# Pairwise embedding interactions of 39 fields followed by a dense tower

A Trainium2 kernel in raw Bass, and a series of changes to it. Each change is traced through the code, then its result is given.

The kernel handles 512 samples in 16 blocks of 32. The Pool queue gathers embedding rows into three slots of `gathered`; the vector engine splits them into three bf16 parts and transposes them, and the tensor engine spreads them into field pairs whose products are weighted and summed in PSUM. The scalar and vector engines evacuate the field columns and the transposed sums from PSUM as high and low halves, and the sync queue copies `columns` into the block-diagonal `diag` that the dot products read. After every four blocks the second layer and the tower run on `w1_sb`, `wt1_sb`, `wt2_sb` and `wt3_sb`, interleaved with later blocks except for the last four. The tensor, scalar and vector engines each run a static list made by `orders()` from time steps, with 7 steps to a block, and semaphore counts order everything between queues.

## The inputs

The reference program's inputs, by name, type and shape:

~~~text
dense_ctx: float32 [512, 16]
ids: int32 [512, 39]
tbl_0: float32 [1000, 16]
tbl_1: float32 [125000, 16]
tbl_2: float32 [1000, 16]
tbl_3: float32 [125000, 16]
tbl_4: float32 [12500, 16]
tbl_5: float32 [1000, 16]
tbl_6: float32 [125000, 16]
tbl_7: float32 [12500, 16]
tbl_8: float32 [1250, 16]
tbl_9: float32 [12500, 16]
tbl_10: float32 [125000, 16]
tbl_11: float32 [125000, 16]
tbl_12: float32 [12500, 16]
tbl_13: float32 [125000, 16]
tbl_14: float32 [1000, 16]
tbl_15: float32 [12500, 16]
tbl_16: float32 [1250, 16]
tbl_17: float32 [12500, 16]
tbl_18: float32 [1250, 16]
tbl_19: float32 [125000, 16]
tbl_20: float32 [1250, 16]
tbl_21: float32 [125000, 16]
tbl_22: float32 [125000, 16]
tbl_23: float32 [12500, 16]
tbl_24: float32 [125000, 16]
tbl_25: float32 [1250, 16]
tbl_26: float32 [1000, 16]
tbl_27: float32 [12500, 16]
tbl_28: float32 [125000, 16]
tbl_29: float32 [1250, 16]
tbl_30: float32 [125000, 16]
tbl_31: float32 [12500, 16]
tbl_32: float32 [1250, 16]
tbl_33: float32 [1250, 16]
tbl_34: float32 [1250, 16]
tbl_35: float32 [1000, 16]
tbl_36: float32 [1000, 16]
tbl_37: float32 [1000, 16]
tbl_38: float32 [125000, 16]
W_top1: float32 [272, 512]
b_top1: float32 [512]
W_top2: float32 [512, 256]
b_top2: float32 [256]
W_top3: float32 [256, 1]
L0_rec_W0: float32 [1, 1521, 128]
L0_rec_W1: float32 [1, 4992, 128]
~~~

## The kernel

This version passes the check below.

~~~python
from contextlib import ExitStack
import numpy as np
import concourse.bass as bass
from concourse import mybir
ALU = mybir.AluOpType
ACT = mybir.ActivationFunctionType
F32 = mybir.dt.float32
F32R = mybir.dt.float32r
BF16 = mybir.dt.bfloat16
I32 = mybir.dt.int32
U32 = mybir.dt.uint32
P = 128
FIELDS = 39
DIM = 16
BATCH = 512
BLOCK = 32
QUARTER = 10
BLOCKS = BATCH // BLOCK
GROUP = 128
GROUPS = BATCH // GROUP
COLS = BLOCK * DIM
SUB = P // DIM
SUBS = BLOCK // SUB
WIDE = FIELDS + 1
TILES = 6
LEFT = FIELDS * (FIELDS + 1) // 2 - TILES * P
QUAD = 32
H1, H2 = 512, 256
def first_of_pair():
    return [p % FIELDS for p in range(P)]
def pair_tiles():
    first = first_of_pair()
    room = {i: TILES * first.count(i) for i in range(FIELDS)}
    partners = {i: [i] if i >= LEFT else [] for i in range(FIELDS)}
    need = {i: room[i] - len(partners[i]) for i in range(FIELDS)}
    open_fields = list(range(FIELDS))
    while open_fields:
        open_fields.sort(key=lambda i: (need[i], i))
        v = open_fields.pop(0)
        wins = need[v]
        for n, w in enumerate(open_fields):
            if n < wins:
                partners[v].append(w)
            else:
                partners[w].append(v)
                need[w] -= 1
        assert 0 <= wins <= len(open_fields)
    assert all(len(partners[i]) == room[i] for i in range(FIELDS))
    tiles = []
    for _ in range(TILES):
        tiles.append([partners[i].pop() for i in first])
    return tiles
def part_row(field, part):
    return QUAD * (field // QUARTER) + part * QUARTER + field % QUARTER
def selections():
    sel = np.zeros((P, TILES + 1, P), np.float32)
    back = np.zeros((P, WIDE), np.float32)
    tiles = [first_of_pair(), *pair_tiles()]
    for n, fields in enumerate(tiles):
        for p, i in enumerate(fields):
            for part in range(3):
                sel[part_row(i, part), n, p] = 1
    for i in range(FIELDS):
        for part in range(3):
            back[part_row(i, part), i] = 1
    return sel, back
def pair_rows():
    first, none = first_of_pair(), FIELDS * FIELDS
    ij = np.full((TILES + 1, P), none)
    ji = np.full((TILES + 1, P), none)
    for t, second in enumerate(pair_tiles()):
        for p, (i, j) in enumerate(zip(first, second)):
            ij[t, p] = i * FIELDS + j
            if i != j:
                ji[t, p] = j * FIELDS + i
    for n in range(3):
        for i in range(LEFT):
            ij[TILES, FIELDS * n + i] = i * FIELDS + i
    return ij, ji
NMLP = 4
STEPS = TILES + 1
TENSOR = dict(first=-3.51, second=(-3.43, -3.32, -3.09, -2.19, -1.71, -0.56),
              tile=(-0.0, 1.0, 2.0, 3.0, 4.0, 6.0), sum_squares=5.68, columns=-0.86, x1=8.68,
              dot=(10.74, 10.9, 11.77, 12.05))
SCALAR = dict(first=-2.73, high=(-1.73, -1.71, -0.8, -0.66, 4.2, 4.84), squares=2.8, sums=6.9, columns=0.41,
              x1=10.57, dot=(12.12, 12.27, 13.05, 13.06))
VECTOR = dict(product=(-4.16, -4.1, -3.16, -1.71, -1.14, -0.22), low=(-2.36, -1.86, -1.18, -0.66, 2.03, 3.28),
              squares=2.5, split=(-6.51, -6.31, -5.53, -5.32, -5.15), columns=0.72, x1=8.88)
GROUP_TENSOR = (dict(layer2=6.22, rate=2.58, tower=(23.18, 26.7, 31.41)),
                dict(layer2=6.11, rate=2.84, tower=(24.45, 27.61, 30.02)),
                dict(layer2=6.49, rate=2.72, tower=(22.71, 30.79, 31.9)))
GROUP_SCALAR = ((23.33, 26.23, 29.15, 32.32), (22.1, 26.57, 28.3, 32.76), (21.63, 26.88, 32.35, 75.59))
GROUP_VECTOR = (23.59, 23.68, 25.09)
def orders(tensor=TENSOR, scalar=SCALAR, vector=VECTOR, group_tensor=GROUP_TENSOR, group_scalar=GROUP_SCALAR,
           group_vector=GROUP_VECTOR):
    pe, act, dve = [], [], []
    for k in range(BLOCKS):
        for items, table in ((pe, tensor), (act, scalar), (dve, vector)):
            for name, steps in table.items():
                if isinstance(steps, float):
                    items.append((STEPS * k + steps, (name, k)))
                else:
                    items.extend((STEPS * k + step, (name, k, n)) for n, step in enumerate(steps))
    for g in range(GROUPS - 1):
        end = STEPS * (GROUP // BLOCK) * (g + 1)
        when = group_tensor[g]
        pe.extend((end + when["layer2"] + i / when["rate"], ("layer2", g, i)) for i in range(FIELDS))
        pe.extend((end + step, ("tower", g, n + 1)) for n, step in enumerate(when["tower"]))
        act.extend((end + step, ("tower", g, n)) for n, step in enumerate(group_scalar[g]))
        dve.append((end + group_vector[g], ("h1", g)))
    return [[what for _, what in sorted(items, key=lambda x: x[0])] for items in (pe, act, dve)]
def build(nc, table, ids, w0_ij, w0_ji, w1, sel, back, ident, dense, wt1, bt1, wt2, bt2, wt3, out):
    ctx = ExitStack()
    with ctx:
        def sb(name, shape, dt=F32):
            return ctx.enter_context(nc.sbuf_tensor(name, shape, dt))
        def bank(name, shape=(P, COLS), dt=F32):
            return ctx.enter_context(nc.psum_tensor(name, list(shape), dt))
        def sem(name):
            return ctx.enter_context(nc.semaphore(name))
        NPROD, NPART, NGATHER, NTURN = 5, 7, 3, 3
        pe_order, act_order, dve_order = orders()
        ids_sb = sb("ids_sb", [P, BLOCKS + 1, QUARTER], I32)
        rows = sb("rows", [P, BLOCKS, QUARTER], I32)
        gathered = sb("gathered", [P, NGATHER, QUARTER, DIM])
        rest = sb("rest", [P, QUARTER, DIM])
        parts = sb("parts", [P, 2, DIM // 2, QUAD, 2], BF16)
        turned = sb("turned", [P, NTURN, COLS], BF16)
        sel_f = sb("sel_f", [P, TILES + 1, P])
        sel_sb = sb("sel_sb", [P, TILES + 1, P], BF16)
        back_f = sb("back_f", [P, WIDE])
        back_sb = sb("back_sb", [P, WIDE], BF16)
        ident_f = sb("ident_f", [P, P])
        w0a = sb("w0a", [P, TILES + 1, P])
        w0b = sb("w0b", [P, TILES + 1, P])
        w0_hi = sb("w0_hi", [P, TILES + 1, P], F32R)
        w0_lo = sb("w0_lo", [P, TILES, P], F32R)
        first = sb("first", [P, 2, COLS])
        prod = sb("prod", [P, NPROD, COLS])
        prod_hi = sb("prod_hi", [P, NPART, COLS], F32R)
        prod_lo = sb("prod_lo", [P, NPART, COLS], F32R)
        square = sb("square", [P, 2, COLS])
        square_parts = sb("square_parts", [P, 2, COLS], F32R)
        x1 = sb("x1", [P, COLS])
        turned_hi = sb("turned_hi", [P, 2, SUBS, P], F32R)
        turned_lo = sb("turned_lo", [P, 2, SUBS, P], F32R)
        columns = sb("columns", [P, 2, SUBS, 2, WIDE], F32R)
        diag = sb("diag", [P, 2, SUBS, 2, SUB * WIDE], F32R)
        dots = sb("dots", [P, 2, WIDE, GROUP])
        w1_sb = sb("w1_sb", [P, FIELDS, P])
        dense_sb = sb("dense_sb", [P, GROUPS, DIM])
        dense_t = sb("dense_t", [DIM, BATCH])
        wt1_sb = sb("wt1_sb", [P, 2, H1])
        wtd_sb = sb("wtd_sb", [DIM, H1])
        wt2_sb = sb("wt2_sb", [P, H1 // P, H2])
        wt3_sb = sb("wt3_sb", [P, H2 // P])
        bt1_sb = sb("bt1_sb", [P, H1 // P])
        bt2_sb = sb("bt2_sb", [P, H2 // P])
        z2 = sb("z2", [P, GROUP])
        h1_dense = sb("h1_dense", [P, H1 // P, GROUP * (GROUPS - 1)])
        h1 = sb("h1", [P, H1 // P, GROUP])
        h2 = sb("h2", [P, H2 // P, GROUP])
        y = sb("y", [1, BATCH])
        copies = [bank(f"copies{i}") for i in range(3)]
        sums = [bank(f"sums{i}") for i in range(2)]
        ring = [bank(f"ring{i}") for i in range(2)]
        tower = bank("tower")
        dense_banks = [*sums, tower, sums[0]]
        h1_banks = [*copies, sums[0]]
        h2_banks = [sums[1], ring[0]]
        y_bank = ring[1]
        ids_in = sem("ids_in")
        sel_in = sem("sel_in")
        w0_in = sem("w0_in")
        w1_in = sem("w1_in")
        dense_in = sem("dense_in")
        tower_in = sem("tower_in")
        block_in = [sem(f"block_in{i}") for i in range(NGATHER)]
        diag_in = [sem(f"diag_in{i}") for i in range(2)]
        stored = sem("stored")
        ready = sem("ready")
        missing = sem("missing")
        zeroed = sem("zeroed")
        rows_ready = sem("rows_ready")
        dense_full = sem("dense_full")
        dense_stored = sem("dense_stored")
        rest_step = sem("rest_step")
        parts_ready = sem("parts_ready")
        turned_ready = sem("turned_ready")
        copied = sem("copied")
        first_ready = sem("first_ready")
        prod_ready = sem("prod_ready")
        hi_ready = sem("hi_ready")
        lo_ready = sem("lo_ready")
        tile_used = sem("tile_used")
        squared = sem("squared")
        square_hi = sem("square_hi")
        square_ready = sem("square_ready")
        square_used = sem("square_used")
        sums_stored = sem("sums_stored")
        ring_full = sem("ring_full")
        ring_drained = sem("ring_drained")
        ring_low = sem("ring_low")
        tower_full = sem("tower_full")
        tower_drained = sem("tower_drained")
        h1_summed = sem("h1_summed")
        last_h1_full = sem("last_h1_full")
        last_h1 = sem("last_h1")
        last_h2_full = sem("last_h2_full")
        last_h2 = [sem(f"last_h2_{n}") for n in range(H2 // P)]
        last_y_full = sem("last_y_full")
        last_y = sem("last_y")
        copy_order = [x for x in pe_order if x[0] in ("first", "second")]
        copy_no = {what: n for n, what in enumerate(copy_order)}
        ring_order = [("dense", 0)] + [x for x in pe_order if x[0] in ("columns", "x1", "dot")]
        ring_no = {what: n for n, what in enumerate(ring_order)}
        low_no = {what: n for n, what in enumerate(x for x in ring_order if x[0] in ("columns", "x1"))}
        def by_sub(of):
            return of[:, 0:SUBS * WIDE].rearrange("p (s i) -> p s i", i=WIDE)
        block = ctx.enter_context(nc.Block())
        @block.sync
        def _(sp):
            sp.dma_start(ids_sb[:], ids).then_inc(ids_in, 16)
            sp.dma_start(sel_f[:], sel).then_inc(sel_in, 16)
            sp.dma_start(back_f[:], back).then_inc(sel_in, 16)
            sp.dma_start(ident_f[:], ident).then_inc(sel_in, 16)
            sp.dma_start(w0a[:], w0_ij).then_inc(w0_in, 16)
            sp.dma_start(w0b[:], w0_ji).then_inc(w0_in, 16)
            sp.dma_start(dense_sb[:], dense.rearrange("(g b) d -> b g d", b=GROUP)).then_inc(dense_in, 16)
            sp.dma_start(wtd_sb[:], wt1[2 * P:2 * P + DIM, :]).then_inc(dense_in, 16)
            sp.dma_start(bt1_sb[:], bt1).then_inc(dense_in, 16)
            def load_weights(k):
                if k == 0:
                    sp.dma_start(wt1_sb[:], wt1[0:2 * P, :].rearrange("(k p) n -> p k n", p=P)).then_inc(tower_in, 16)
                if k == 1:
                    half = FIELDS // 2
                    by_field = w1.rearrange("(i j) h -> j i h", i=FIELDS)
                    sp.dma_start(w1_sb[:, 0:half, :], by_field[:, 0:half, :]).then_inc(w1_in, 16)
                    sp.dma_start(w1_sb[:, half:FIELDS, :], by_field[:, half:FIELDS, :]).then_inc(w1_in, 16)
                if k == 2:
                    sp.dma_start(wt2_sb[:], wt2.rearrange("(k p) n -> p k n", p=P)).then_inc(tower_in, 16)
                    sp.dma_start(wt3_sb[:], wt3).then_inc(tower_in, 16)
                    sp.dma_start(bt2_sb[:], bt2).then_inc(tower_in, 16)
            sp.wait_ge(zeroed, 3)
            for k in range(BLOCKS):
                sp.wait_ge(ring_low, low_no["columns", k] + 1)
                if k >= 2:
                    sp.wait_ge(ring_full, ring_no["dot", k - 2, SUBS - 1] + 1)
                for b in range(SUB):
                    sp.dma_start(diag[DIM * b:DIM * b + DIM, k % 2, :, :, WIDE * b:WIDE * b + WIDE].bitcast(F32),
                                 columns[DIM * b:DIM * b + DIM, k % 2, :, :, :].bitcast(F32))\
                        .then_inc(diag_in[k % 2], 16)
                load_weights(k)
            sp.wait_ge(last_y, 1)
            sp.dma_start(out.rearrange("b o -> o b"), y[:]).then_inc(stored, 16)
            sp.wait_ge(stored, 16)
        @block.gpsimd
        def _(pool):
            pool.memset(gathered[3 * QUAD:P, :, QUARTER - 1, :], 0.0).then_inc(missing, 1)
            pool.wait_ge(rows_ready, 1)
            for k in range(BLOCKS):
                if k >= NGATHER:
                    pool.wait_ge(parts_ready, k - NGATHER + 1)
                for q in range(QUARTER):
                    if k >= 2 and q % 2 == 0:
                        pool.wait_ge(prod_ready, TILES * (k - 2) + q // 2 + 1)
                    n = P if 3 * QUARTER + q < FIELDS else 3 * QUAD
                    pool.indirect_dma_start(
                        gathered[0:n, k % NGATHER, q, :], None, table,
                        bass.IndirectOffsetOnAxis(ap=rows[0:n, k, q:q + 1], axis=0)).then_inc(block_in[k % NGATHER], 16)
        @block.vector
        def _(dve):
            dve.wait_ge(ids_in, 16)
            nc.vector.tensor_tensor(rows[:], ids_sb[:, 0:BLOCKS, :],
                                    ids_sb[:, BLOCKS:BLOCKS + 1, :].broadcast_to([P, BLOCKS, QUARTER]),
                                    ALU.add).then_inc(rows_ready, 1)
            nc.vector.memset(parts[:, :, :, 3 * QUARTER:QUAD, :], 0.0).then_inc(ready, 1)
            dve.wait_ge(sel_in, 48)
            nc.vector.tensor_copy(sel_sb[:], sel_f[:]).then_inc(ready, 1)
            nc.vector.tensor_copy(back_sb[:], back_f[:]).then_inc(ready, 1)
            dve.wait_ge(w0_in, 32)
            nc.vector.tensor_tensor(w0a[:], w0a[:], w0b[:], ALU.add).then_inc(ready, 1)
            dve.wait_ge(ready, 4)
            nc.vector.tensor_copy(w0_hi[:], w0a[:]).then_inc(ready, 1)
            dve.wait_ge(ready, 5)
            nc.vector.tensor_tensor(w0_lo[:], w0a[:, 0:TILES, :], w0_hi[:, 0:TILES, :], ALU.subtract).then_inc(ready, 1)
            nc.vector.tensor_tensor(w0_hi[QUAD:2 * QUAD, TILES, :], w0a[QUAD:2 * QUAD, TILES, :],
                                    w0_hi[QUAD:2 * QUAD, TILES, :], ALU.subtract).then_inc(ready, 1)
            nc.vector.memset(diag[:].bitcast(F32), 0.0).then_inc(zeroed, 1)
            nc.vector.memset(columns[:, :, :, 0, FIELDS:WIDE].bitcast(F32), 1.0).then_inc(zeroed, 1)
            nc.vector.memset(columns[:, :, :, 1, FIELDS:WIDE].bitcast(F32), 0.0).then_inc(zeroed, 1)
            def split(k, step):
                g = gathered[:, k % NGATHER, :, :].rearrange("p q (e t) -> p e q t", t=2)
                r = rest[:].rearrange("p q (e t) -> p e q t", t=2)
                high, middle, low = (parts[:, k % 2, :, QUARTER * n:QUARTER * n + QUARTER, :] for n in range(3))
                if step == 0:
                    dve.wait_ge(block_in[k % NGATHER], 16 * QUARTER * (k // NGATHER + 1))
                    if k == 0:
                        dve.wait_ge(missing, 1)
                    if k >= 2:
                        dve.wait_ge(turned_ready, k - 1)
                    nc.vector.tensor_copy(high, g).then_inc(rest_step, 1)
                if step == 1:
                    dve.wait_ge(rest_step, 3 * k + 1)
                    nc.vector.tensor_tensor(r, g, high, ALU.subtract).then_inc(rest_step, 1)
                if step == 2:
                    dve.wait_ge(rest_step, 3 * k + 2)
                    nc.vector.tensor_copy(middle, r).then_inc(rest_step, 1)
                if step == 3:
                    dve.wait_ge(rest_step, 3 * k + 3)
                    nc.vector.tensor_tensor(low, r, middle, ALU.subtract).then_inc(parts_ready, 1)
                if step == 4:
                    dve.wait_ge(parts_ready, k + 1)
                    if k >= NTURN:
                        was = k - NTURN
                        dve.wait_ge(copied, copy_no["second", was, TILES - 1] + 1)
                        dve.wait_ge(ring_full, ring_no["columns", was] + 1)
                    nc.vector.transpose(turned[:, k % NTURN, :].bitcast(U32).rearrange("p (b e) -> p e b", b=BLOCK),
                                        parts[:, k % 2, :, :, :].rearrange("p e r t -> p e (r t)").bitcast(U32))\
                        .then_inc(turned_ready, 1)
            def product(k, t):
                m = TILES * k + t
                n = copy_no["second", k, t]
                dve.wait_ge(first_ready, k + 1)
                dve.wait_ge(copied, n + 1)
                if m >= NPROD:
                    dve.wait_ge(lo_ready, m - NPROD + 1)
                nc.vector.tensor_tensor(prod[:, m % NPROD, :], first[:, k % 2, :], copies[n % 3][:], ALU.mult)\
                    .then_inc(prod_ready, 1)
            def low(k, t):
                m = TILES * k + t
                dve.wait_ge(hi_ready, m + 1)
                if m >= NPART:
                    dve.wait_ge(tile_used, m - NPART + 1)
                nc.vector.tensor_tensor(prod_lo[:, m % NPART, :], prod[:, m % NPROD, :],
                                        prod_hi[:, m % NPART, :], ALU.subtract).then_inc(lo_ready, 1)
            def square_low(k):
                dve.wait_ge(square_hi, k + 1)
                half = square_parts[64:P, k % 2, :]
                nc.vector.tensor_tensor(half, square[64:P, k % 2, :], half, ALU.subtract).then_inc(square_ready, 1)
            def columns_low(k):
                n = ring_no["columns", k]
                dve.wait_ge(ring_drained, n + 1)
                if k >= 2:
                    dve.wait_ge(diag_in[k % 2], 16 * SUB * (k // 2))
                nc.vector.tensor_tensor(columns[:, k % 2, :, 1, 0:FIELDS], by_sub(ring[n % 2])[:, :, 0:FIELDS],
                                        columns[:, k % 2, :, 0, 0:FIELDS], ALU.subtract).then_inc(ring_low, 1)
            def h1_sum(g):
                dve.wait_ge(tower_full, NMLP * g + 2)
                if g == 0:
                    dve.wait_ge(dense_stored, H1 // P)
                nc.vector.tensor_tensor(h1[:], tower[:].rearrange("p (n b) -> p n b", b=GROUP),
                                        h1_dense[:, :, GROUP * g:GROUP * g + GROUP], ALU.add).then_inc(h1_summed, 1)
            def turned_low(k):
                n = ring_no["x1", k]
                dve.wait_ge(ring_drained, n + 1)
                if k >= 2:
                    dve.wait_ge(ring_full, ring_no["dot", k - 2, SUBS - 1] + 1)
                nc.vector.tensor_tensor(turned_lo[:, k % 2, :, :], ring[n % 2][:].rearrange("p (s h) -> p s h", h=P),
                                        turned_hi[:, k % 2, :, :], ALU.subtract).then_inc(ring_low, 1)
            for what in dve_order:
                {"split": split, "columns": columns_low, "product": product, "low": low,
                 "squares": square_low, "x1": turned_low, "h1": h1_sum}[what[0]](*what[1:])
            dve.wait_ge(tower_in, 16 * 4)
            dve.wait_ge(last_h2_full, 2)
            nc.vector.tensor_scalar(h2[:, 1, :], h2_banks[1][:, 0:GROUP], bt2_sb[:, 1:2], 0.0,
                                    ALU.add, ALU.max).then_inc(last_h2[1], 1)
        @block.scalar
        def _(act):
            def store_columns(k):
                n = ring_no["columns", k]
                act.wait_ge(ring_full, n + 1)
                if k >= 2:
                    act.wait_ge(diag_in[k % 2], 16 * SUB * (k // 2))
                nc.scalar.copy(columns[:, k % 2, :, 0, 0:FIELDS], by_sub(ring[n % 2])[:, :, 0:FIELDS])\
                    .then_inc(ring_drained, 1)
            def store_first(k):
                n = copy_no["first", k]
                act.wait_ge(copied, n + 1)
                if k >= 2:
                    act.wait_ge(prod_ready, TILES * (k - 1))
                    act.wait_ge(squared, k - 1)
                nc.scalar.copy(first[:, k % 2, :], copies[n % 3][:]).then_inc(first_ready, 1)
            def high(k, t):
                m = TILES * k + t
                act.wait_ge(prod_ready, m + 1)
                if m >= NPART:
                    act.wait_ge(tile_used, m - NPART + 1)
                    act.wait_ge(lo_ready, m - NPART + 1)
                nc.scalar.copy(prod_hi[:, m % NPART, :], prod[:, m % NPROD, :]).then_inc(hi_ready, 1)
            def square_both(k):
                act.wait_ge(first_ready, k + 1)
                if k >= 2:
                    act.wait_ge(square_ready, k - 1)
                    act.wait_ge(square_used, k - 1)
                nc.scalar.activation(square[:, k % 2, :], first[:, k % 2, :], ACT.Square).then_inc(squared, 1)
                act.wait_ge(squared, k + 1)
                nc.scalar.copy(square_parts[:, k % 2, :], square[:, k % 2, :]).then_inc(square_hi, 1)
            def store_x1(k):
                act.wait_ge(tile_used, TILES * (k + 1))
                if k:
                    act.wait_ge(ring_full, ring_no["x1", k - 1] + 1)
                nc.scalar.copy(x1[:], sums[k % 2][:]).then_inc(sums_stored, 1)
            def store_turned(k):
                n = ring_no["x1", k]
                act.wait_ge(ring_full, n + 1)
                if k >= 2:
                    act.wait_ge(ring_full, ring_no["dot", k - 2, SUBS - 1] + 1)
                nc.scalar.copy(turned_hi[:, k % 2, :, :], ring[n % 2][:].rearrange("p (s h) -> p s h", h=P))\
                    .then_inc(ring_drained, 1)
            def store_dots(k, s):
                n = ring_no["dot", k, s]
                g, at = divmod(k * BLOCK + s * SUB, GROUP)
                act.wait_ge(ring_full, n + 1)
                if g >= 2 and at == 0:
                    act.wait_ge(tower_full, NMLP * (g - 2) + 2)
                nc.scalar.copy(dots[:, g % 2, :, at:at + SUB].rearrange("p i b -> p b i"),
                               ring[n % 2][:, 0:SUB * WIDE].rearrange("p (b i) -> p b i", i=WIDE))\
                    .then_inc(ring_drained, 1)
            def tower_step(g, step):
                act.wait_ge(tower_full, NMLP * g + step + 1)
                if step == 0:
                    last = nc.scalar.copy(z2[:], tower[:, 0:GROUP])
                if step == 1:
                    act.wait_ge(h1_summed, g + 1)
                    last = nc.scalar.activation(h1[:], h1[:], ACT.Relu)
                if step == 2:
                    for n in range(H2 // P):
                        last = nc.scalar.activation(h2[:, n, :], tower[:, GROUP * n:GROUP * n + GROUP], ACT.Relu,
                                                    bias=bt2_sb[:, n:n + 1])
                if step == 3:
                    last = nc.scalar.copy(y[:, GROUP * g:GROUP * g + GROUP], tower[0:1, 0:GROUP])
                last.then_inc(tower_drained, 1)
            def store_dense():
                act.wait_ge(ring_full, 1)
                nc.scalar.copy(dense_t[:], ring[0][0:DIM, :]).then_inc(ring_drained, 1)
                for n in range(H1 // P):
                    act.wait_ge(dense_full, n + 1)
                    nc.scalar.activation(h1_dense[:, n, :], dense_banks[n][:, 0:GROUP * (GROUPS - 1)], ACT.Identity,
                                         bias=bt1_sb[:, n:n + 1]).then_inc(dense_stored, 1)
            store_dense()
            for what in act_order:
                {"columns": store_columns, "first": store_first,
                 "high": high, "squares": square_both, "sums": store_x1, "x1": store_turned,
                 "dot": store_dots, "tower": tower_step}[what[0]](*what[1:])
            tower_step(GROUPS - 1, 0)
            for n in range(H1 // P):
                act.wait_ge(last_h1_full, n + 1)
                nc.scalar.activation(h1[:, n, :], h1_banks[n][:, 0:GROUP], ACT.Relu,
                                     bias=bt1_sb[:, n:n + 1]).then_inc(last_h1, 1)
            act.wait_ge(last_h2_full, 1)
            nc.scalar.activation(h2[:, 0, :], h2_banks[0][:, 0:GROUP], ACT.Relu, bias=bt2_sb[:, 0:1]).then_inc(last_h2[0], 1)
            act.wait_ge(last_y_full, 1)
            nc.scalar.copy(y[:, GROUP * (GROUPS - 1):], y_bank[0:1, 0:GROUP]).then_inc(last_y, 1)
        @block.tensor
        def _(pe):
            def free_ring(n):
                if n >= 2:
                    was = ring_order[n - 2]
                    if was in low_no:
                        pe.wait_ge(ring_low, low_no[was] + 1)
                    else:
                        pe.wait_ge(ring_drained, n - 1)
            def turn_dense():
                pe.wait_ge(dense_in, 16 * 3)
                pe.wait_ge(sel_in, 48)
                for g in range(GROUPS):
                    mm = pe.transpose(ring[0][0:DIM, GROUP * g:GROUP * g + GROUP], dense_sb[:, g, :], ident_f[:])
                mm.then_inc(ring_full, 1)
                pe.wait_ge(ring_drained, 1)
                for n in range(H1 // P):
                    if n == len(dense_banks) - 1:
                        pe.wait_ge(dense_stored, 1)
                    pe.matmul(dense_banks[n][:, 0:GROUP * (GROUPS - 1)], wtd_sb[:, P * n:P * n + P],
                              dense_t[:, 0:GROUP * (GROUPS - 1)], start=True, stop=True).then_inc(dense_full, 1)
            def fields_by_column(k):
                pe.wait_ge(turned_ready, k + 1)
                n = ring_no["columns", k]
                free_ring(n)
                for s in range(SUBS):
                    mm = pe.matmul(ring[n % 2][:, WIDE * s:WIDE * s + WIDE], turned[:, k % NTURN, P * s:P * s + P], back_sb[:],
                                   start=True, stop=True)
                mm.then_inc(ring_full, 1)
            def copy_rows(what):
                n = copy_no[what]
                kind, k = what[0:2]
                e = 0 if kind == "first" else 1 + what[-1]
                if kind == "first":
                    pe.wait_ge(turned_ready, k + 1)
                if n >= 3:
                    was = copy_order[n - 3]
                    if was[0] == "first":
                        pe.wait_ge(first_ready, was[1] + 1)
                    else:
                        pe.wait_ge(prod_ready, TILES * was[1] + was[2] + 1)
                pe.matmul(copies[n % 3][:], sel_sb[:, e, :], turned[:, k % NTURN, :],
                          start=True, stop=True).then_inc(copied, 1)
            def add_tile(k, t):
                m = TILES * k + t
                if t == 0:
                    pe.wait_ge(ready, 7)
                    if k == 0:
                        pe.wait_ge(dense_stored, H1 // P)
                if t == 0 and k >= 2:
                    pe.wait_ge(sums_stored, k - 1)
                pe.wait_ge(lo_ready, m + 1)
                hi, lo = prod_hi[:, m % NPART, :], prod_lo[:, m % NPART, :]
                to = sums[k % 2][:]
                pe.matmul(to, w0_hi[:, t, :], hi, start=(t == 0), stop=False)
                pe.matmul(to, w0_hi[:, t, :], lo, start=False, stop=False)
                pe.matmul(to, w0_lo[:, t, :], hi, start=False, stop=(t == TILES - 1)).then_inc(tile_used, 1)
            def add_squares(k):
                pe.wait_ge(square_ready, k + 1)
                pe.matmul(sums[k % 2][:], w0_hi[:, TILES, :], square_parts[:, k % 2, :], start=False, stop=False)\
                    .then_inc(square_used, 1)
            def turn_x1(k):
                pe.wait_ge(sums_stored, k + 1)
                n = ring_no["x1", k]
                free_ring(n)
                for s in range(SUBS):
                    mm = pe.transpose(ring[n % 2][:, P * s:P * s + P], x1[:, P * s:P * s + P], ident_f[:])
                mm.then_inc(ring_full, 1)
            def dot(k, s):
                n = ring_no["dot", k, s]
                pe.wait_ge(ring_low, low_no["x1", k] + 1)
                pe.wait_ge(diag_in[k % 2], 16 * SUB * (k // 2 + 1))
                free_ring(n)
                to = ring[n % 2][:, 0:SUB * WIDE]
                hi, lo = turned_hi[:, k % 2, s, :], turned_lo[:, k % 2, s, :]
                pe.matmul(to, hi, diag[:, k % 2, s, 0, :], start=True, stop=False)
                pe.matmul(to, hi, diag[:, k % 2, s, 1, :], start=False, stop=False)
                pe.matmul(to, lo, diag[:, k % 2, s, 0, :], start=False, stop=True).then_inc(ring_full, 1)
            def second_layer(g, i):
                if i == 0:
                    pe.wait_ge(w1_in, 32)
                    if g:
                        pe.wait_ge(tower_drained, NMLP * g)
                    pe.wait_ge(ring_drained, ring_no["dot", 4 * g + 3, SUBS - 1] + 1)
                mm = pe.matmul(tower[:, 0:GROUP], w1_sb[:, i, :], dots[:, g % 2, i, :],
                               start=(i == 0), stop=(i == FIELDS - 1))
                if i == FIELDS - 1:
                    mm.then_inc(tower_full, 1)
            def tower_step(g, step):
                pe.wait_ge(tower_drained, NMLP * g + step)
                if step == 1:
                    if g == 0:
                        pe.wait_ge(tower_in, 16 * 4)
                    for n in range(H1 // P):
                        to, cols = tower[:, GROUP * n:GROUP * n + GROUP], slice(P * n, P * n + P)
                        pe.matmul(to, wt1_sb[:, 0, cols], dots[:, g % 2, FIELDS, :], start=True, stop=False)
                        mm = pe.matmul(to, wt1_sb[:, 1, cols], z2[:], start=False, stop=True)
                if step == 2:
                    for n in range(H2 // P):
                        for j in range(H1 // P):
                            mm = pe.matmul(tower[:, GROUP * n:GROUP * n + GROUP], wt2_sb[:, j, P * n:P * n + P],
                                           h1[:, j, :], start=(j == 0), stop=(j == H1 // P - 1))
                if step == 3:
                    for j in range(H2 // P):
                        mm = pe.matmul(tower[0:1, 0:GROUP], wt3_sb[:, j:j + 1], h2[:, j, :],
                                       start=(j == 0), stop=(j == H2 // P - 1))
                mm.then_inc(tower_full, 1)
            def last_first_layer(n):
                to, cols = h1_banks[n][:, 0:GROUP], slice(P * n, P * n + P)
                pe.matmul(to, wt1_sb[:, 0, cols], dots[:, (GROUPS - 1) % 2, FIELDS, :], start=True, stop=False)
                pe.matmul(to, wtd_sb[:, cols], dense_t[:, GROUP * (GROUPS - 1):], start=False, stop=False)
            turn_dense()
            for what in pe_order:
                if what[0] in ("first", "second"):
                    copy_rows(what)
                else:
                    {"columns": fields_by_column,
                     "tile": add_tile, "sum_squares": add_squares, "x1": turn_x1, "dot": dot,
                     "layer2": second_layer, "tower": tower_step}[what[0]](*what[1:])
            pe.wait_ge(prod_ready, TILES * BLOCKS)
            pe.wait_ge(first_ready, BLOCKS)
            pe.wait_ge(sums_stored, BLOCKS)
            pe.wait_ge(ring_drained, ring_no["dot", BLOCKS - 1, SUBS - 1] + 1)
            last_first_layer(0)
            last_first_layer(1)
            for i in range(FIELDS):
                second_layer(GROUPS - 1, i)
            last_first_layer(2)
            last_first_layer(3)
            pe.wait_ge(tower_drained, NMLP * (GROUPS - 1) + 1)
            for n in range(H1 // P):
                pe.matmul(h1_banks[n][:, 0:GROUP], wt1_sb[:, 1, P * n:P * n + P], z2[:],
                          start=False, stop=True).then_inc(last_h1_full, 1)
            for j in range(H1 // P - 1):
                pe.wait_ge(last_h1, j + 1)
                for n in range(H2 // P):
                    pe.matmul(h2_banks[n][:, 0:GROUP], wt2_sb[:, j, P * n:P * n + P], h1[:, j, :],
                              start=(j == 0), stop=False)
            pe.wait_ge(last_h1, H1 // P)
            for n in range(H2 // P):
                pe.matmul(h2_banks[n][:, 0:GROUP], wt2_sb[:, H1 // P - 1, P * n:P * n + P],
                          h1[:, H1 // P - 1, :], start=False, stop=True).then_inc(last_h2_full, 1)
            for j in range(H2 // P):
                pe.wait_ge(last_h2[j], 1)
                mm = pe.matmul(y_bank[0:1, 0:GROUP], wt3_sb[:, j:j + 1], h2[:, j, :],
                               start=(j == 0), stop=(j == H2 // P - 1))
            mm.then_inc(last_y_full, 1)
def kernel(dense_ctx, ids, W_top1, b_top1, W_top2, b_top2, W_top3, L0_rec_W0, L0_rec_W1, **tables):
    import concourse.bacc as bacc
    from concourse.bass_utils import run_bass_kernel_spmd
    tabs = [np.asarray(tables[f"tbl_{i}"]) for i in range(FIELDS)]
    starts = np.cumsum([0] + [t.shape[0] for t in tabs])[:FIELDS]
    indices = np.zeros((4, BLOCK, BLOCKS + 1, QUARTER), np.int32)
    for f in range(4):
        n = min(QUARTER, FIELDS - QUARTER * f)
        of = np.asarray(ids)[:, QUARTER * f:QUARTER * f + n]
        indices[f, :, :BLOCKS, :n] = of.reshape(BLOCKS, BLOCK, n).transpose(1, 0, 2)
        indices[f, :, BLOCKS, :n] = starts[QUARTER * f:QUARTER * f + n]
    sel, back = selections()
    ij, ji = pair_rows()
    w0 = np.concatenate([np.asarray(L0_rec_W0)[0], np.zeros((1, P), np.float32)])
    arrays = {
        "table": np.concatenate(tabs),
        "ids": indices.reshape(P, BLOCKS + 1, QUARTER),
        "w0_ij": np.ascontiguousarray(w0[ij.T]),
        "w0_ji": np.ascontiguousarray(w0[ji.T]),
        "w1": np.asarray(L0_rec_W1)[0],
        "sel": sel,
        "back": back,
        "ident": np.eye(P, dtype=np.float32),
        "dense": np.asarray(dense_ctx),
        "wt1": np.asarray(W_top1),
        "bt1": np.ascontiguousarray(np.asarray(b_top1).reshape(-1, P).T),
        "wt2": np.asarray(W_top2),
        "bt2": np.ascontiguousarray(np.asarray(b_top2).reshape(-1, P).T),
        "wt3": np.ascontiguousarray(np.asarray(W_top3).reshape(-1, P).T),
    }
    nc = bacc.Bacc("TRN2", target_bir_lowering=False, num_devices=1)
    args = {n: nc.dram_tensor(n, a.shape, mybir.dt.from_np(a.dtype), kind="ExternalInput").ap() for n, a in arrays.items()}
    out = nc.dram_tensor("out", (BATCH, 1), F32, kind="ExternalOutput").ap()
    build(nc, **args, out=out)
    return run_bass_kernel_spmd(nc, [arrays], core_ids=[0]).results[0]["out"]
~~~

## The check

Each version is built for the chip and then run in the instruction-level simulator with its race detector on. The run must end, and the outputs must be finite and agree with the reference within bounds. A version can fail by a data race (a PSUM bank conflict among them), a semaphore race, a deadlock, NaN or inf, wrong values, a read of memory that it has not written, or a refusal by the build. The simulator fills memory that was never written with NaN and refuses most reads of bytes that still belong to an earlier tile.

## Change 1, to the kernel above

~~~diff
--- before.py
+++ after.py
@@ -22,6 +22,7 @@
 SUB = P // DIM
 SUBS = BLOCK // SUB
 WIDE = FIELDS + 1
+AHEAD = 23
 TILES = 6
 LEFT = FIELDS * (FIELDS + 1) // 2 - TILES * P
 QUAD = 32
@@ -124,6 +125,7 @@
         rows = sb("rows", [P, BLOCKS, QUARTER], I32)
         gathered = sb("gathered", [P, NGATHER, QUARTER, DIM])
         rest = sb("rest", [P, QUARTER, DIM])
+        pause = sb("pause", [P, BLOCKS * QUARTER, 4])
         parts = sb("parts", [P, 2, DIM // 2, QUAD, 2], BF16)
         turned = sb("turned", [P, NTURN, COLS], BF16)
         sel_f = sb("sel_f", [P, TILES + 1, P])
@@ -182,6 +184,7 @@
         missing = sem("missing")
         zeroed = sem("zeroed")
         rows_ready = sem("rows_ready")
+        paused = sem("paused")
         dense_full = sem("dense_full")
         dense_stored = sem("dense_stored")
         rest_step = sem("rest_step")
@@ -257,17 +260,22 @@
         @block.gpsimd
         def _(pool):
             pool.memset(gathered[3 * QUAD:P, :, QUARTER - 1, :], 0.0).then_inc(missing, 1)
+            pool.wait_ge(missing, 1)
             pool.wait_ge(rows_ready, 1)
             for k in range(BLOCKS):
                 if k >= NGATHER:
                     pool.wait_ge(parts_ready, k - NGATHER + 1)
                 for q in range(QUARTER):
-                    if k >= 2 and q % 2 == 0:
-                        pool.wait_ge(prod_ready, TILES * (k - 2) + q // 2 + 1)
+                    m = QUARTER * k + q
+                    if m >= AHEAD:
+                        pool.wait_ge(tile_used, TILES * (m - AHEAD) // QUARTER + 1)
                     n = P if 3 * QUARTER + q < FIELDS else 3 * QUAD
                     pool.indirect_dma_start(
                         gathered[0:n, k % NGATHER, q, :], None, table,
                         bass.IndirectOffsetOnAxis(ap=rows[0:n, k, q:q + 1], axis=0)).then_inc(block_in[k % NGATHER], 16)
+                    if m:
+                        pool.wait_ge(paused, m)
+                    pool.memset(pause[:, m, :], 0.0).then_inc(paused, 1)
         @block.vector
         def _(dve):
             dve.wait_ge(ids_in, 16)
~~~

The change paces the gathers by `tile_used`, up to `AHEAD` gathers ahead, in place of `prod_ready`, and follows each with a `memset` into `pause` chained on `paused`. Two things are to be checked: whether every `tile_used` count that the Pool queue waits for can be reached from gathers already issued, and whether every read of a `gathered` slot ends before a later gather overwrites it.

The line `pool.wait_ge(tile_used, TILES * (m - AHEAD) // QUARTER + 1)` starts at `m` = 23 and awaits tile 6(m − 23) // 10. Tiles 0 to 3 of block j are first awaited at m = 10j + 23 or later. They stand before `split` and `first` of block j + 1 on their queues, so they need gathers up to 10j + 9. Tiles 4 and 5 stand behind `split` and `first` of block j + 1 and need gathers up to 10j + 19; they are first awaited at m = 10j + 30. Every needed gather is already issued, so each count is reached. The `paused` waits name only memsets already issued.

A slot of `gathered` is read through `g` in steps 0 and 1 of `split`. Step 2 awaits step 1's `rest_step` increment, step 3 awaits `3 * k + 3`, and step 3 alone adds to `parts_ready`. Before block k refills the slot, `pool.wait_ge(parts_ready, k - NGATHER + 1)` requires step 3 of block k − 3, so both reads have ended. The old `prod_ready` wait guarded no reader of the slot.

Verdict: it passes the check.

Result: the version passed the check.

## Change 2, on top of change 1

~~~diff
--- before.py
+++ after.py
@@ -184,7 +184,6 @@
         missing = sem("missing")
         zeroed = sem("zeroed")
         rows_ready = sem("rows_ready")
-        paused = sem("paused")
         dense_full = sem("dense_full")
         dense_stored = sem("dense_stored")
         rest_step = sem("rest_step")
@@ -273,9 +272,7 @@
                     pool.indirect_dma_start(
                         gathered[0:n, k % NGATHER, q, :], None, table,
                         bass.IndirectOffsetOnAxis(ap=rows[0:n, k, q:q + 1], axis=0)).then_inc(block_in[k % NGATHER], 16)
-                    if m:
-                        pool.wait_ge(paused, m)
-                    pool.memset(pause[:, m, :], 0.0).then_inc(paused, 1)
+                    pool.memset(pause[:, m, :], 0.0)
         @block.vector
         def _(dve):
             dve.wait_ge(ids_in, 16)
~~~

The change drops the `paused` semaphore, with the waits and increments that chained the `memset` instructions on `pause` one to the next. Two things are to be checked: whether each `memset` writes bytes of `pause` that no other instruction touches, and whether the order of the gathers against the readers of `gathered` rests only on semaphores that remain.

`pause` has shape `[P, BLOCKS * QUARTER, 4]`, which is 160 slices, and `m = QUARTER * k + q` takes each value from 0 to 159 once. Each `pool.memset(pause[:, m, :], 0.0)` therefore writes four columns of its own, over the same 128 partitions every time. The Trainium skill's "GPSIMD Engine Reference" states that consecutive Pool instructions are no barrier between Q7 cores, and that each core serves its own 16 partitions. A core that runs ahead meets no shared bytes and no other core's partitions. The one memset with another partition range, on `gathered[3 * QUAD:P, :, QUARTER - 1, :]`, is complete before the first of them through `pool.wait_ge(missing, 1)`.

The semaphore `paused` was awaited on the Pool queue alone. The gathers still await `rows_ready` for their indices, `parts_ready` at k − 2 for the slot, and `tile_used` for pace. `split` still awaits `16 * QUARTER * (k // NGATHER + 1)` on `block_in`, the full total of a slot's gathers. Every order between gathers and readers rests on those lines, which remain.

Verdict: it passes the check.

Result: the version passed the check.

## Change 3, on top of change 2

~~~diff
--- before.py
+++ after.py
@@ -125,7 +125,6 @@
         rows = sb("rows", [P, BLOCKS, QUARTER], I32)
         gathered = sb("gathered", [P, NGATHER, QUARTER, DIM])
         rest = sb("rest", [P, QUARTER, DIM])
-        pause = sb("pause", [P, BLOCKS * QUARTER, 4])
         parts = sb("parts", [P, 2, DIM // 2, QUAD, 2], BF16)
         turned = sb("turned", [P, NTURN, COLS], BF16)
         sel_f = sb("sel_f", [P, TILES + 1, P])
@@ -259,7 +258,6 @@
         @block.gpsimd
         def _(pool):
             pool.memset(gathered[3 * QUAD:P, :, QUARTER - 1, :], 0.0).then_inc(missing, 1)
-            pool.wait_ge(missing, 1)
             pool.wait_ge(rows_ready, 1)
             for k in range(BLOCKS):
                 if k >= NGATHER:
@@ -272,7 +270,6 @@
                     pool.indirect_dma_start(
                         gathered[0:n, k % NGATHER, q, :], None, table,
                         bass.IndirectOffsetOnAxis(ap=rows[0:n, k, q:q + 1], axis=0)).then_inc(block_in[k % NGATHER], 16)
-                    pool.memset(pause[:, m, :], 0.0)
         @block.vector
         def _(dve):
             dve.wait_ge(ids_in, 16)
~~~

The change removes the `pause` buffer and its `memset` instructions, and the Pool queue no longer waits on `missing` before the gathers. Two things are to be checked: whether the first `memset` of `gathered` and the gathers write disjoint bytes, and whether `split` reads the zeroed part of `gathered` only after a wait that covers that `memset`.

The memset writes `gathered[3 * QUAD:P, :, QUARTER - 1, :]`: partitions 96 to 127, q = 9, all three slots. A gather writes `gathered[0:n, k % NGATHER, q, :]`, with `n = P if 3 * QUARTER + q < FIELDS else 3 * QUAD`. For q from 0 to 8, 30 + q is below 39, so the gather covers 128 partitions in another column range. For q = 9, 30 + 9 equals 39, so n is 96 and the gather stops at partition 95. The bytes are disjoint and need no order. With `pause` gone, this is also the only memset on the Pool queue, so no second one writes partitions 96 to 127.

The memset adds 1 to `missing`. `split(0, 0)` executes `dve.wait_ge(missing, 1)` before `nc.vector.tensor_copy(high, g)`, and step 1 awaits the `rest_step` increment of that copy. The one memset zeroes all three slots, so the wait also covers blocks 1 and 2, which follow on the same vector queue. No gather touches those bytes later, so the zeros stand for every reuse of a slot.

Verdict: it passes the check.

Result: the version passed the check.

## Change 4, to the kernel above

~~~diff
--- before.py
+++ after.py
@@ -26,6 +26,7 @@
 LEFT = FIELDS * (FIELDS + 1) // 2 - TILES * P
 QUAD = 32
 H1, H2 = 512, 256
+THIRD = 3
 def first_of_pair():
     return [p % FIELDS for p in range(P)]
 def pair_tiles():
@@ -229,20 +230,31 @@
             sp.dma_start(dense_sb[:], dense.rearrange("(g b) d -> b g d", b=GROUP)).then_inc(dense_in, 16)
             sp.dma_start(wtd_sb[:], wt1[2 * P:2 * P + DIM, :]).then_inc(dense_in, 16)
             sp.dma_start(bt1_sb[:], bt1).then_inc(dense_in, 16)
+            def load_w1(n):
+                sp.dma_start(w1_sb[:, THIRD * n:THIRD * n + THIRD, :], w1[:, THIRD * n:THIRD * n + THIRD, :]).then_inc(w1_in, 16)
+            def load_wt1(n):
+                sp.dma_start(wt1_sb[:, n, :], wt1[P * n:P * n + P, :]).then_inc(tower_in, 16)
+            def load_wt2(n):
+                sp.dma_start(wt2_sb[:, 2 * n:2 * n + 2, :], wt2[2 * P * n:2 * P * n + 2 * P, :].rearrange("(k p) n -> p k n", p=P))\
+                    .then_inc(tower_in, 16)
             def load_weights(k):
+                for t in range(TILES):
+                    n = TILES * k + t
+                    sp.wait_ge(prod_ready, n + 1)
+                    if n < FIELDS // THIRD:
+                        load_w1(n)
+                    elif t in (1, 2):
+                        load_wt1(t - 1)
+                    elif t in (3, 4):
+                        load_wt2(t - 3)
+                    else:
+                        sp.dma_start(wt3_sb[:], wt3).then_inc(tower_in, 16)
+                        sp.dma_start(bt2_sb[:], bt2).then_inc(tower_in, 16)
+            for k in range(BLOCKS):
+                if k < 3:
+                    load_weights(k)
                 if k == 0:
-                    sp.dma_start(wt1_sb[:], wt1[0:2 * P, :].rearrange("(k p) n -> p k n", p=P)).then_inc(tower_in, 16)
-                if k == 1:
-                    half = FIELDS // 2
-                    by_field = w1.rearrange("(i j) h -> j i h", i=FIELDS)
-                    sp.dma_start(w1_sb[:, 0:half, :], by_field[:, 0:half, :]).then_inc(w1_in, 16)
-                    sp.dma_start(w1_sb[:, half:FIELDS, :], by_field[:, half:FIELDS, :]).then_inc(w1_in, 16)
-                if k == 2:
-                    sp.dma_start(wt2_sb[:], wt2.rearrange("(k p) n -> p k n", p=P)).then_inc(tower_in, 16)
-                    sp.dma_start(wt3_sb[:], wt3).then_inc(tower_in, 16)
-                    sp.dma_start(bt2_sb[:], bt2).then_inc(tower_in, 16)
-            sp.wait_ge(zeroed, 3)
-            for k in range(BLOCKS):
+                    sp.wait_ge(zeroed, 3)
                 sp.wait_ge(ring_low, low_no["columns", k] + 1)
                 if k >= 2:
                     sp.wait_ge(ring_full, ring_no["dot", k - 2, SUBS - 1] + 1)
@@ -250,7 +262,6 @@
                     sp.dma_start(diag[DIM * b:DIM * b + DIM, k % 2, :, :, WIDE * b:WIDE * b + WIDE].bitcast(F32),
                                  columns[DIM * b:DIM * b + DIM, k % 2, :, :, :].bitcast(F32))\
                         .then_inc(diag_in[k % 2], 16)
-                load_weights(k)
             sp.wait_ge(last_y, 1)
             sp.dma_start(out.rearrange("b o -> o b"), y[:]).then_inc(stored, 16)
             sp.wait_ge(stored, 16)
@@ -361,7 +372,7 @@
             for what in dve_order:
                 {"split": split, "columns": columns_low, "product": product, "low": low,
                  "squares": square_low, "x1": turned_low, "h1": h1_sum}[what[0]](*what[1:])
-            dve.wait_ge(tower_in, 16 * 4)
+            dve.wait_ge(tower_in, 16 * 6)
             dve.wait_ge(last_h2_full, 2)
             nc.vector.tensor_scalar(h2[:, 1, :], h2_banks[1][:, 0:GROUP], bt2_sb[:, 1:2], 0.0,
                                     ALU.add, ALU.max).then_inc(last_h2[1], 1)
@@ -532,7 +543,7 @@
                 pe.matmul(to, lo, diag[:, k % 2, s, 0, :], start=False, stop=True).then_inc(ring_full, 1)
             def second_layer(g, i):
                 if i == 0:
-                    pe.wait_ge(w1_in, 32)
+                    pe.wait_ge(w1_in, 16 * (FIELDS // THIRD))
                     if g:
                         pe.wait_ge(tower_drained, NMLP * g)
                     pe.wait_ge(ring_drained, ring_no["dot", 4 * g + 3, SUBS - 1] + 1)
@@ -544,7 +555,7 @@
                 pe.wait_ge(tower_drained, NMLP * g + step)
                 if step == 1:
                     if g == 0:
-                        pe.wait_ge(tower_in, 16 * 4)
+                        pe.wait_ge(tower_in, 16 * 6)
                     for n in range(H1 // P):
                         to, cols = tower[:, GROUP * n:GROUP * n + GROUP], slice(P * n, P * n + P)
                         pe.matmul(to, wt1_sb[:, 0, cols], dots[:, g % 2, FIELDS, :], start=True, stop=False)
@@ -618,7 +629,7 @@
         "ids": indices.reshape(P, BLOCKS + 1, QUARTER),
         "w0_ij": np.ascontiguousarray(w0[ij.T]),
         "w0_ji": np.ascontiguousarray(w0[ji.T]),
-        "w1": np.asarray(L0_rec_W1)[0],
+        "w1": np.ascontiguousarray(np.asarray(L0_rec_W1)[0].reshape(FIELDS, P, P).transpose(1, 0, 2)),
         "sel": sel,
         "back": back,
         "ident": np.eye(P, dtype=np.float32),
~~~

The change splits the weight loads into smaller DMAs, issues them ahead of the first three blocks' `diag` copies behind waits on `prod_ready`, and lays `w1` out by partition on the host. Two things are to be checked: whether each `prod_ready` count can be reached without a `diag` copy queued behind it, and whether the waits on `w1_in` and `tower_in` equal the totals their DMAs add.

The new waits run from `prod_ready` 1 to 18, in `load_weights(k)` for k below 3. In the order lists `product(k, 5)` stands at 7k − 0.22 and its copy `second` at 7k − 0.56, while the first dot product that needs block k's `diag` stands at 7k + 10.74. The dots placed before that copy belong to block k − 2 or earlier, whose `diag` copies were issued in earlier trips. Gathers of block 2 await `prod_ready` 5 at most. Each count is thus reached with block k's copies still unissued, and `sp.wait_ge(zeroed, 3)` still precedes the first copy.

For n from 0 to 12 `load_w1(n)` adds 16 each, 208 in all, which is `16 * (FIELDS // THIRD)`. For n = 13 to 17 come two loads of `wt1_sb`, two of `wt2_sb`, then `wt3_sb` and `bt2_sb`: six DMAs, 96, which is `16 * 6` in both waits. The slices cover all 39 fields, and the host's `transpose(1, 0, 2)` matches the partition-first source. Both totals equal their waits.

Verdict: it passes the check.

Result: the version passed the check.

## Change 5, on top of change 4

~~~diff
--- before.py
+++ after.py
@@ -543,7 +543,7 @@
                 pe.matmul(to, lo, diag[:, k % 2, s, 0, :], start=False, stop=True).then_inc(ring_full, 1)
             def second_layer(g, i):
                 if i == 0:
-                    pe.wait_ge(w1_in, 16 * (FIELDS // THIRD))
+                    pe.wait_ge(w1_in, 32)
                     if g:
                         pe.wait_ge(tower_drained, NMLP * g)
                     pe.wait_ge(ring_drained, ring_no["dot", 4 * g + 3, SUBS - 1] + 1)
~~~

The change lowers the count of `w1_in` for which `second_layer` waits from `16 * (FIELDS // THIRD)` to 32. Two things are to be checked: whether a count of 32 on `w1_in` shows that every slice of `w1_sb` the matmuls read has landed, and whether any slice that it does not cover is ordered before its matmul by another wait.

Thirteen calls of `load_w1` add 16 each to `w1_in`, 208 in all, and `second_layer` reads all 39 fields of `w1_sb`. The loads are paced by `prod_ready`, and no load awaits another's completion, so 32 increments can come from engines of any of them. The count of 32 does not show that every slice has landed.

`load_w1(12)` is issued in `load_weights(2)`, ahead of the `diag` copies of blocks 2 and 3 on the sync queue. On the tensor queue the dots of block 3 end at 33.05 and `second_layer(0, 0)` follows at 34.22. Those dots execute `pe.wait_ge(diag_in[k % 2], 16 * SUB * (k // 2 + 1))`, 256, the full total of blocks 1 and 3. A `diag` copy spans 16 partitions and a load 128, so both use all 16 engines. The Trainium skill's "DMA: Bandwidth & Descriptors" says an engine's semaphore increment lands only after every earlier write of that engine. The full count of the later copies therefore proves that all thirteen loads have landed, with `w1_in` at 208, before `second_layer` reaches its wait on `w1_in` and before the first matmul reads them.

Verdict: it passes the check.

Result: the version passed the check.

## Change 6, on top of change 4

~~~diff
--- before.py
+++ after.py
@@ -27,6 +27,7 @@
 QUAD = 32
 H1, H2 = 512, 256
 THIRD = 3
+W1_EARLY = 7
 def first_of_pair():
     return [p % FIELDS for p in range(P)]
 def pair_tiles():
@@ -238,21 +239,25 @@
                 sp.dma_start(wt2_sb[:, 2 * n:2 * n + 2, :], wt2[2 * P * n:2 * P * n + 2 * P, :].rearrange("(k p) n -> p k n", p=P))\
                     .then_inc(tower_in, 16)
             def load_weights(k):
-                for t in range(TILES):
-                    n = TILES * k + t
-                    sp.wait_ge(prod_ready, n + 1)
-                    if n < FIELDS // THIRD:
+                if k == 0:
+                    for n in range(W1_EARLY):
+                        sp.wait_ge(block_in[1], 16 * (n + 1))
                         load_w1(n)
-                    elif t in (1, 2):
-                        load_wt1(t - 1)
-                    elif t in (3, 4):
-                        load_wt2(t - 3)
-                    else:
-                        sp.dma_start(wt3_sb[:], wt3).then_inc(tower_in, 16)
-                        sp.dma_start(bt2_sb[:], bt2).then_inc(tower_in, 16)
+                if k == 1:
+                    for n in range(W1_EARLY, FIELDS // THIRD):
+                        sp.wait_ge(block_in[2], 16 * (n - W1_EARLY + 1))
+                        load_w1(n)
+                    for n in range(2):
+                        sp.wait_ge(block_in[2], 16 * (2 * n + 7))
+                        load_wt1(n)
+                if k == 2:
+                    for n in range(2):
+                        sp.wait_ge(block_in[0], 16 * (QUARTER + 2 * n + 2))
+                        load_wt2(n)
+                    sp.dma_start(wt3_sb[:], wt3).then_inc(tower_in, 16)
+                    sp.dma_start(bt2_sb[:], bt2).then_inc(tower_in, 16)
             for k in range(BLOCKS):
-                if k < 3:
-                    load_weights(k)
+                load_weights(k)
                 if k == 0:
                     sp.wait_ge(zeroed, 3)
                 sp.wait_ge(ring_low, low_no["columns", k] + 1)
~~~

The change paces the weight loads by counts of `block_in` in place of `prod_ready`, and spreads them over the first three blocks by `W1_EARLY`. Two things are to be checked: whether each awaited `block_in` count can be reached without a `diag` copy queued behind it, and whether the loads issued still add up to the counts of `w1_in` and `tower_in` that their readers await.

The awaited counts come from gathers of blocks 1, 2 and 3. Block 1's gathers have no pacing wait, and those of blocks 2 and 3 await products of blocks 0 and 1, which need no `diag` copy queued behind the waits. Each count can be reached. The loads still number 13 on `w1_in`, 208, and six on `tower_in`, 96, which match their readers.

What decides is the meaning of a partial count. For k = 1 Pool issues ten gathers, each adding 16 to `block_in[1]`, and waits for none of them in between. `sp.wait_ge(block_in[1], 16 * (n + 1))` begins at 16 out of 160. The Trainium skill's "DMA: Bandwidth & Descriptors" says each engine posts its own +1, and that DMAs in flight on one semaphore fill each other's counts. Any of the ten can thus supply the sixteenth increment, so the wait names no particular gather: a semaphore race at the first wait of `load_weights(0)`.

The wait only times `load_w1`, which touches no gathered byte, so on a chip the ambiguity shifts the load and harms no data; the check's rule is broken.

Verdict: it fails with a semaphore race.

Result: the version failed with a semaphore race.

~~~text
SemaphoreRace: SP (I-62) waits for semaphore $107 block_in1 >= 16, which can be met by Pool (I-295) (incremented it to 16) and also by Pool (I-322) (incremented it to 160): on hardware the wait may pass after either.
~~~
